# A change to a kernel

A Trainium2 kernel in Tile. Each change is traced through the code before it is run; then its result is given, and at the end why.

## The inputs

From the reference program:

~~~python
kernel_name = 'mk_conv_attn_hybrid_d4_conv_nhwc128_9c205d'
~~~

The reference program's inputs, by name, type and shape:

~~~text
x: float32 [8, 56, 56, 128]
L0_conv_w_in: float32 [128, 128]
L0_conv_b_in: float32 [128]
L0_conv_dw_w: float32 [128, 1, 3, 3]
L0_conv_dw_b: float32 [128]
L0_conv_bn_g: float32 [128]
L0_conv_bn_b: float32 [128]
L0_conv_bn_m: float32 [128]
L0_conv_bn_v: float32 [128]
L0_conv_w_off: float32 [128, 72]
L0_conv_b_off: float32 [72]
L0_conv_w_msk: float32 [128, 36]
L0_conv_b_msk: float32 [36]
L0_conv_w_out: float32 [128, 128]
L0_conv_b_out: float32 [128]
L0_conv_ln1_g: float32 [128]
L0_conv_ln1_b: float32 [128]
L0_conv_w_fc1: float32 [128, 512]
L0_conv_b_fc1: float32 [512]
L0_conv_w_fc2: float32 [512, 128]
L0_conv_b_fc2: float32 [128]
L0_conv_ln2_g: float32 [128]
L0_conv_ln2_b: float32 [128]
L0_conv_gamma1: float32 [128]
L0_conv_gamma2: float32 [128]
L2_attn_W_k: float32 [128, 128]
L2_attn_W_q: float32 [128, 128]
L2_attn_W_v: float32 [128, 128]
L2_attn_W_o: float32 [128, 128]
L2_ffn_gate_w: float32 [64, 128]
L2_ffn_gate_b: float32 [64]
L2_ffn_weight1: float32 [64, 129, 512]
L2_ffn_weight2: float32 [64, 513, 128]
L3_attn_w_in: float32 [384, 128]
L3_attn_w_out: float32 [128, 128]
L3_attn_b_out: float32 [128]
L3_attn_ln_w: float32 [128]
L3_ffn_gate_w: float32 [64, 128]
L3_ffn_gate_b: float32 [64]
L3_ffn_weight1: float32 [64, 129, 512]
L3_ffn_weight2: float32 [64, 513, 128]
~~~

## The kernel

This version passes the check below. Parts that the changes do not touch are left out, as marked.

~~~python
from contextlib import ExitStack
import concourse.bass as bass
import concourse.tile as tile
from concourse import mybir
from concourse._compat import with_exitstack
from concourse.masks import make_identity
F32 = mybir.dt.float32
I32 = mybir.dt.int32
U32 = mybir.dt.uint32
AF = mybir.ActivationFunctionType
ALU = mybir.AluOpType
AX = mybir.AxisListType
PSUM = bass.MemoryType.PSUM
DRAM = bass.MemoryType.DRAM
NB, IH, IW, C = 8, 56, 56, 128
S = IH * IW
T = 112
NT = S // T
GT = 4
NG = NT // GT
QC = GT * T
KT = -(-S // 128)
PW = IW + 2
GRP, NP, CG = 4, 9, 32
GP = GRP * NP
NPOS = (PW - 2) * PW + PW - 1
PT = -(-NPOS // 128)
XPAD = PT * 128 + PW + 2
VW = IW + 4
PH, PX, NX = 7, 4, 14
SW = PX + 4
KP = (PH + 4) * SW
R4 = 4 * C
WB, WCOLS, WSTEP, WITER, WEPS = 64, NB * S * C // 64, 9, 5, 0.01
WHALF = WCOLS // 2
HD, DK = 8, 16
H3, D3 = 4, 32
E, HID, EG = 64, 512, 4
AHEAD = 4
# ... lines 40 to 45 stand in the diff
    pass
def make_consts(tc, pool):
    nc = tc.nc
    k = Consts()
    k.ident = pool.tile([128, 128], F32, name="ident")
    make_identity(nc, k.ident)
    k.eps = pool.tile([128, 1], F32, name="eps_col")
    nc.vector.memset(k.eps, EPS)
    k.mhalf = pool.tile([128, 32], F32, name="mhalf")
    nc.vector.memset(k.mhalf, -0.5)
    k.ones = pool.tile([1, 128], F32, name="ones_row")
    nc.vector.memset(k.ones, 1.0)
    k.expert = pool.tile([128, E], F32, name="expert")
    nc.vector.tensor_tensor(k.expert, k.ident[:, :E], k.ident[:, E:], ALU.add)
    return k
def row_bc(nc, pool, ap, parts, name):
    t = pool.tile([parts, ap.shape[-1]], F32, name=name)
    nc.sync.dma_start(t, ap.partition_broadcast(parts))
    return t
def col(nc, pool, ap, name):
    n = ap.shape[0] // 128
    t = pool.tile([128, n], F32, name=name)
    with nc.allow_non_contiguous_dma(reason="a small vector over the partitions"):
        nc.sync.dma_start(t, ap.rearrange("(n p) -> p n", p=128))
    return t
def norm_stats(nc, k, pool, x, n, tag):
    st = pool.tile([T, n, 6], F32, tag=tag + "st", name=tag + "st")
    mv = pool.tile([T, n, 2], F32, tag=tag + "mv", name=tag + "mv")
    rs = pool.tile([T, n], F32, tag=tag + "rs", name=tag + "rs")
    for i in range(n):
        nc.vector.bn_stats(st[:, i], x[:, i])
        nc.vector.bn_aggr(mv[:, i], st[:, i])
    nc.scalar.activation(rs, mv[:, :, 1], AF.Sqrt, bias=k.eps[:T])
    nc.vector.reciprocal(rs, rs)
    return mv, rs
def normalize(nc, out, x, mv, rs, i):
    nc.vector.tensor_scalar(
        out, x, mv[:, i, 0:1], rs[:, i : i + 1], ALU.subtract, ALU.mult
    )
def transpose_group(nc, k, ps, tag, dst, src, copy):
    p = ps.tile([128, GT, T], F32, tag=tag, name="p_tr")
    for i in range(GT):
        nc.tensor.transpose(p[:, i, :], src[:, i, :], k.ident[:T, :T])
    copy(dst, p.rearrange("p a b -> p (a b)"))
def conv_layer(tc, k, x, w, z):
    nc = tc.nc
    n_batch = x.shape[0]
    with ExitStack() as ctx:
        cp = ctx.enter_context(tc.tile_pool(name="l0c", bufs=1))
        dp = ctx.enter_context(tc.tile_pool(name="l0d", bufs=1, space=DRAM))
# ... lines 96 to 98 left out
        q.om = dp.tile([n_batch, T, NT, 3 * GP], F32, name="om_d")
        q.strips = dp.tile([n_batch, NX, VW, SW, C], F32, name="strips")
        q.tab = dp.tile([PT * 128 * GRP, 4 * CG], F32, name="tab")
# ... lines 102 to 125 left out
        with ExitStack() as pre:
            ip = pre.enter_context(tc.tile_pool(name="l0i", bufs=1))
            hp = pre.enter_context(tc.tile_pool(name="l0h", bufs=2))
# ... lines 129 to 153 left out
            rows = q.strips.rearrange("n k y s c -> (n k) y (s c)")
# ... lines 155 to 164 left out
            for i in range(2):
                xp = ip.tile([C, PW, PW], F32, name=f"xp{i}")
                nc.gpsimd.memset(xp, 0.0)
                images.append(xp)
            for n in range(n_batch):
# ... lines 170 to 173 left out
                xp = images[n % 2]
# ... lines 175 to 207 left out
                acc = hp.tile([C, IH, IW], F32, name="acc")
# ... lines 209 to 258 left out
        taken = nc.values_load(near[0:1, 0:1], min_val=0, max_val=1)
# ... lines 260 to 275 left out
def advance(gens, n=1):
    for g in list(gens[:n]):
        try:
            next(g)
        except StopIteration:
            gens.remove(g)
def sample_near(tc, k, q, n_batch):
    nc = tc.nc
    with ExitStack() as ctx:
        bp = ctx.enter_context(tc.tile_pool(name="snb", bufs=1))
        op = ctx.enter_context(tc.tile_pool(name="sno", bufs=1))
        xp = ctx.enter_context(tc.tile_pool(name="snx", bufs=3))
        hp = ctx.enter_context(tc.tile_pool(name="snh", bufs=1))
        rp = ctx.enter_context(tc.tile_pool(name="snr", bufs=2))
        wp = ctx.enter_context(tc.tile_pool(name="snw", bufs=2))
# ... lines 291 to 293 left out
        WS = KP * GRP + SW * GRP - (PX - 1) * GRP
# ... lines 295 to 301 left out
        def weights(n):
            nc.gpsimd.memset(windows[:, :, :, : 5 * GRP], 0.0)
            for r0 in range(0, PH, 2):
# ... lines 305 to 328 left out
                for p in range(NP):
                    i, j = p // 3, p % 3
                    pr = rp.tile([T, 2 * PX, 3, 3 * GRP], F32, name="pr")[:, : n_r * PX]
# ... lines 332 to 341 left out
        def turn(t):
            first = t * WS - (t // PX * SW + t % PX) * GRP
# ... lines 344 to 374 left out
        def finish(n, r, xt, zt):
            p = ps.tile([C, QC], F32, tag="m", name="p_y")
            nc.tensor.matmul(
                p,
                q.w_out,
                smp[:, r * GT : (r + 1) * GT].rearrange("p t a -> p (t a)"),
                start=True,
                stop=True,
            )
            yT = wp.tile([C, QC], F32, name="yT")
            nc.scalar.activation(yT, p, AF.Identity, bias=q.b_out)
            yield from mlp(tc, k, q, wp, ps, n, r, yT, xt, zt)
# ... lines 387 to 413 left out
    st = wp.tile([T, GT, 6], F32, name="st")
    mv = wp.tile([T, GT, 2], F32, name="mv")
    rs = wp.tile([T, GT], F32, name="rs")
# ... lines 417 to 477 left out
        bp = ctx.enter_context(tc.tile_pool(name="sab", bufs=1))
        wp = ctx.enter_context(tc.tile_pool(name="saw", bufs=1))
# ... lines 480 to 482 left out
        with tc.tile_pool(name="sac", bufs=1) as tp:
            corner_table(tc, k, q, x, n, tp, ps)
        with tc.tile_pool(name="saa", bufs=1) as tp:
# ... lines 486 to 526 left out
def corner_table(tc, k, q, x, n, bp, ps):
# ... lines 528 to 532 left out
    xp = bp.tile([C, XPAD], F32, name="xp")
# ... lines 534 to 552 left out
    for i in range(PT):
# ... lines 554 to 567 left out
        src = p.rearrange("p c (g d) -> p g c d", g=GRP)
# ... lines 569 to 579 left out
def corners(tc, q, n, bp, idx, wt):
# ... lines 581 to 589 left out
    py = bp.tile([T, 1], F32, name="py")
# ... lines 591 to 619 left out
    at = bp.tile([T, 2, NT, GP], F32, name="at")
# ... lines 621 to 632 left out
    low = bp.tile([T, 2, NT, GP], F32, name="low")
# ... lines 634 to 660 left out
def whiten_layer(tc, k, z, y):
    nc = tc.nc
    n_half = -(-WCOLS // WSTEP) // 2
    first = (0, -WHALF % WSTEP)
# ... lines 665 to 668 left out
    with ExitStack() as ctx:
        bp = ctx.enter_context(tc.tile_pool(name="l1b", bufs=1))
        wp = ctx.enter_context(tc.tile_pool(name="l1w", bufs=3))
# ... lines 672 to 686 left out
        for h in range(2):
            rows = slice(h * WB, (h + 1) * WB)
# ... lines 689 to 730 left out
        sq = bp.tile([WB, WB], F32, name="sq")
# ... lines 732 to 749 left out
        zm = k.ident[:WB, :WB]
        for _ in range(WITER):
# ... lines 752 to 765 left out
        both = bp.tile([2 * WB, 2 * WB], F32, name="both")
        nc.vector.memset(both, 0.0)
        nc.vector.tensor_copy(both[:WB, :WB], dm)
        p = ps2.tile([2 * WB, WB], F32, tag="ns", name="p_low")
        nc.tensor.matmul(p[WB:], k.ident[:WB, :WB], dm, start=True, stop=True)
        nc.vector.tensor_copy(both[WB:, WB:], p[WB:])
        for c in range(0, WHALF, WC):
            nc.vector.tensor_scalar(
                x[:, c : c + WC], x[:, c : c + WC], mean, None, ALU.subtract
            )
            o = wp.tile([2 * WB, WC], F32, name="o")
            for i in range(0, WC, 512):
                p = ps.tile([2 * WB, 512], F32, tag="m", name="p_o")
                nc.tensor.matmul(
                    p, both, x[:, c + i : c + i + 512], start=True, stop=True
# ... lines 781 to 783 left out
                else:
                    nc.scalar.copy(o[:, i : i + 512], p)
            for h in range(2):
                nc.sync.dma_start(
                    yf[:, h * WHALF + c : h * WHALF + c + WC],
                    o[h * WB : (h + 1) * WB],
                )
def load_tokens(nc, dst, src):
    nc.sync.dma_start(dst, src.rearrange("(t p) c -> p t c", p=T))
def norm_and_transpose(nc, k, pool, ps, tag, x, xn, xT):
    mv, rs = norm_stats(nc, k, pool, x, NT, "nt")
    for t in range(NT):
        normalize(nc, xn[:, t], x[:, t], mv, rs, t)
    for g in range(NG):
        transpose_group(
            nc,
            k,
            ps,
            tag,
            xT[:, g * QC : (g + 1) * QC],
            xn[:, g * GT : (g + 1) * GT],
            nc.scalar.copy if g % 2 else nc.vector.tensor_copy,
# ... lines 806 to 812 stand in the diff
        cp = ctx.enter_context(tc.tile_pool(name="akc", bufs=1))
        bp = ctx.enter_context(tc.tile_pool(name="akb", bufs=2))
        ps = ctx.enter_context(tc.tile_pool(name="akp", bufs=6, space=PSUM))
        vas = []
        for i in range(2):
            va = cp.tile([128, 2, KT, 4, 32], F32, name=f"va{i}")
            nc.gpsimd.memset(va, 0.0)
            nc.gpsimd.memset(va[:, :, : KT - 1, :, DK : DK + 1], 1.0)
            nc.gpsimd.memset(va[: S - 128 * (KT - 1), :, KT - 1, :, DK : DK + 1], 1.0)
            vas.append(va)
        tops = cp.tile([128, n_b], F32, name="tops")
        wk = w.wk.rearrange("p h d -> p (h d)")
        for n in range(n_b):
# ... lines 826 to 831 stand in the diff
                nc.vector.bn_stats(st[:, i], t_sb[:, i])
                nc.vector.bn_aggr(mv[:, i], st[:, i])
            rs = rsqrt(nc, k, bp, mv, NT)
            xT = bp.tile([C, S], F32, name="xT")
            for g in range(NG):
                xn = bp.tile([T, GT, C], F32, name="xn")
                for i in range(GT):
                    normalize(nc, xn[:, i], t_sb[:, g * GT + i], mv, rs, g * GT + i)
                transpose_group(
                    nc, k, ps, "m", xT[:, g * QC : (g + 1) * QC], xn, nc.scalar.copy
                )
            kT = bp.tile([128, 2, S], F32, name="kT", bufs=1)
            for g in range(2):
                for c in range(NG):
                    cols = slice(c * QC, (c + 1) * QC)
                    p = ps.tile([128, QC], F32, tag="m", name="p_h")
                    nc.tensor.matmul(
                        p, wk[:, g * 128 : (g + 1) * 128], xT[:, cols], start=True, stop=True
                    )
                    if c % 2:
                        nc.scalar.activation(
                            kT[:, g, cols], p, AF.Identity, bias=w.one16, scale=DK**-0.25
                        )
                    else:
                        nc.vector.tensor_scalar(
                            kT[:, g, cols], p, DK**-0.25, w.one16, ALU.mult, ALU.add
                        )
                nc.sync.dma_start(kT_out[n, g], kT[:, g])
            va = vas[n % 2]
            for t, m in key_tiles():
                p = ps.tile([128, 2, 4, DK], F32, tag="m", name="p_v")
                nc.tensor.matmul(
                    p[:m].rearrange("p g j d -> p (g j d)"),
                    xT[:, t * 128 : t * 128 + m],
# ... lines 866 to 869 left out
                if t % 2:
                    nc.scalar.copy(va[:m, :, t, :, :DK], p[:m])
                else:
                    nc.vector.tensor_copy(va[:m, :, t, :, :DK], p[:m])
            for g in range(2):
                nc.sync.dma_start(va_out[n, g], va[:, g].rearrange("p t j d -> p (t j d)"))
            sq = bp.tile([128, 2 * KT * 4, DK], F32, name="sq", bufs=1)
            v = va.rearrange("p g t j d -> p (g t j) d")[:, :, :DK]
            nc.gpsimd.tensor_tensor(sq, v, v, ALU.mult)
            top = bp.tile([128, 2 * KT * 4], F32, name="top")
            nc.vector.tensor_reduce(top, sq, AX.X, ALU.add)
            nc.vector.tensor_reduce(tops[:, n : n + 1], top, AX.X, ALU.max)
        col = cp.tile([128, 1], F32, name="top_c")
        nc.vector.tensor_reduce(col, tops, AX.X, ALU.max)
        p = ps.tile([1, 128], F32, tag="m", name="p_tc")
        nc.tensor.transpose(p, col, k.ident)
        one = cp.tile([1, 1], F32, name="top_1")
        nc.vector.tensor_reduce(one, p, AX.X, ALU.max)
        p = ps.tile([128, 1], F32, tag="m", name="p_low")
        nc.tensor.matmul(p, k.ones, one, start=True, stop=True)
        nc.vector.tensor_scalar(low, p, -(DK**-0.5), None, ALU.mult)
        nc.vector.tensor_scalar(small, low[:1], -SMALL, None, ALU.is_ge)
        nc.vector.tensor_scalar(low, low, 1.0, None, ALU.subtract)
        nc.vector.tensor_tensor(low, low, w.one16, ALU.mult)
def rsqrt(nc, k, pool, mv, n):
    m = mv.shape[0]
    rs = pool.tile([m, n], F32, name="rs")
# ... lines 897 to 1026 stand in the diff
    nc = tc.nc
    n_b = yv.shape[1]
    with tc.For_i(0, n_b) as n:
        with tc.tile_pool(name="tok1", bufs=1) as tp:
            t = tp.tile([T, NT, C], F32, name="t")
            for h in range(2):
                nc.sync.dma_start(t[h * IW : (h + 1) * IW], yv[h, n])
            with ExitStack() as ctx:
                bp = ctx.enter_context(tc.tile_pool(name="aab", bufs=1))
                wp = ctx.enter_context(tc.tile_pool(name="aaw", bufs=2))
                att = bp.tile([T, NT, C], F32, name="att")
                for g in range(2):
                    attention_any(tc, k, w, kT_in[n, g], va_in[n, g], att, g)
                psm = ctx.enter_context(tc.tile_pool(name="aam", bufs=2, space=PSUM))
                for g in range(NG):
                    tiles = slice(g * GT, (g + 1) * GT)
                    aT = wp.tile([C, QC], F32, name="aT")
                    transpose_group(nc, k, psm, "m", aT, att[:, tiles], nc.scalar.copy)
                    p = psm.tile([T, GT, C], F32, tag="m", name="p_o")
                    for i in range(GT):
                        nc.tensor.matmul(
                            p[:, i], aT[:, i * T : (i + 1) * T], w.wo, start=True, stop=True
                        )
                    nc.vector.tensor_tensor(t[:, tiles], t[:, tiles], p, ALU.add)
            nc.sync.dma_start(t_g[n].rearrange("(t p) c -> p t c", p=T), t)
    with ExitStack() as ctx:
        bp = ctx.enter_context(tc.tile_pool(name="arb", bufs=1))
        wp = ctx.enter_context(tc.tile_pool(name="arw", bufs=2))
        ps = ctx.enter_context(tc.tile_pool(name="arp", bufs=4, space=PSUM))
        for n in range(n_b):
            t = bp.tile([T, NT, C], F32, name="t")
            load_tokens(nc, t, t_g[n])
            nc.sync.dma_start(t_out[n].rearrange("(t p) c -> p t c", p=T), t)
            xT = bp.tile([C, S], F32, name="xT")
            norm_and_transpose(nc, k, wp, ps, "m", t, t, xT)
            pr = bp.tile([E, S], F32, name="pr")
            for c in range(NG):
                cols = slice(c * QC, (c + 1) * QC)
                p = ps.tile([E, QC], F32, tag="m", name="p_g")
                nc.tensor.matmul(p, gate_w, xT[:, cols], start=True, stop=True)
                nc.vector.tensor_scalar(pr[:, cols], p, gate_b, None, ALU.add)
            for _ in choose(nc, k, wp, ps, pr, t_out[n], routes[n], pooled[:, n]):
                pass
def divide(nc, k, wp, psm, av_sb, att, g, c):
    p = psm.tile([T, GT, 4, 32], F32, tag="m", name="p_av")
    for i in range(GT):
        nc.tensor.transpose(
            p[:, i].rearrange("p j d -> p (j d)"),
            av_sb[:, i * T : (i + 1) * T],
            k.ident,
        )
    r = wp.tile([T, GT, 4], F32, name="r")
    nc.vector.reciprocal(r, p[:, :, :, DK])
    nc.vector.tensor_tensor(
        att[:, c * GT : (c + 1) * GT, 64 * g : 64 * g + 64].rearrange(
            "p i (j d) -> p i j d", j=4
        ),
        p[:, :, :, :DK],
        r.unsqueeze(3).to_broadcast([T, GT, 4, DK]),
        ALU.mult,
    )
def attention_any(tc, k, w, kT_in, va_in, att, g):
    nc = tc.nc
    with ExitStack() as ctx:
        bp = ctx.enter_context(tc.tile_pool(name="anb", bufs=1))
        wp = ctx.enter_context(tc.tile_pool(name="anw", bufs=3))
        pss = ctx.enter_context(tc.tile_pool(name="ans", bufs=2, space=PSUM))
        psa = ctx.enter_context(tc.tile_pool(name="ana", bufs=2, space=PSUM))
        psm = ctx.enter_context(tc.tile_pool(name="anm", bufs=2, space=PSUM))
        kT = bp.tile([128, S], F32, name="kT")
        nc.sync.dma_start(kT, kT_in)
        va = bp.tile([128, KT, 4, 32], F32, name="va")
# ... lines 1099 to 1105 left out
        for t in range(NT):
            for j in range(4):
                rows = slice(32 * j, 32 * j + DK)
# ... lines 1109 to 1139 left out
        for c in range(NG):
            av = psa.tile([128, QC], F32, tag="av", name="av")
            for t, m in key_tiles():
                for jj in range(2):
                    s = pss.tile([128, 2, 512], F32, tag="s", name="p_s")
                    for u in range(2):
                        rows = slice(32 * (2 * jj + u), 32 * (2 * jj + u) + 32)
# ... lines 1147 to 1164 left out
            av_sb = wp.tile([128, QC], F32, name="av_sb")
            nc.vector.tensor_copy(av_sb, av)
            divide(nc, k, wp, psm, av_sb, att, g, c)
def choose(nc, k, wp, ps, pr, t_in, route, pooled):
# ... lines 1169 to 1171 left out
    at = wp.tile([E, TOP], U32, name="at")
# ... lines 1173 to 1198 left out
    for _ in range(4):
        yield
    rows = wp.tile([128, NC], I32, name="rows")
# ... lines 1202 to 1205 left out
    for _ in range(4):
        yield
    st = wp.tile([128, NC, 6], F32, name="cst")
    mv = wp.tile([128, NC, 2], F32, name="cmv")
# ... lines 1210 to 1212 left out
    rs = rsqrt(nc, k, wp, mv, NC)
# ... lines 1214 to 1233 left out
class Spread:
    def __init__(self, tc, pool, n_b):
# ... lines 1236 to 1238 left out
        self.rows = pool.tile([128, n_b, NC], I32, name="s_r")
    def prepare(self, tc, n, wp, route, t_in, first):
# ... lines 1241 to 1247 left out
        rows = wp.tile([128, NC], I32, name="rows")
# ... lines 1249 to 1259 left out
                out = wp.tile([128, TOP * E], F32, name="same")
# ... lines 1261 to 1267 left out
    def run(self, tc, oe_in, dest):
        nc = tc.nc
        n_b = oe_in.shape[0]
# ... lines 1271 to 1273 left out
        with tc.tile_pool(name="spp", bufs=4, space=PSUM) as ps:
            for n in range(n_b):
                p = ps.tile([128, NC, C], F32, name="p_s")
# ... lines 1277 to 1295 left out
class Experts:
# ... lines 1297 to 1317 left out
    def run(self, k, pooled, out):
        tc = self.tc
        nc = tc.nc
        n_b = pooled.shape[1]
        with ExitStack() as ctx:
            cp = ctx.enter_context(tc.tile_pool(name="exc", bufs=1))
# ... lines 1324 to 1331 left out
            for q in range(n_q):
                w1, w2 = loaded[q]
                p = ps.tile([128, HID], F32, tag="h", name="p_h")
                rows = [p[32 * j : 32 * j + 32] for j in range(EG)]
# ... lines 1336 to 1383 left out
def context_sums(tc, k, w, t_in, xT_out, tot, den):
    nc = tc.nc
    n_b = len(t_in)
    with ExitStack() as ctx:
        cp = ctx.enter_context(tc.tile_pool(name="csc", bufs=1))
        bp = ctx.enter_context(tc.tile_pool(name="csb", bufs=3))
        wp = ctx.enter_context(tc.tile_pool(name="csw", bufs=3))
# ... lines 1391 to 1393 left out
        def group(n, g):
# ... lines 1395 to 1400 left out
            rs, mv = group_stats(nc, k, wp, t)
            yield
            ms = minus_mean(nc, wp, rs, mv)
            xn = wp.tile([T, GT, C], F32, name="xn", bufs=6)
            scale_shift(nc, xn, t, rs, ms)
            yield
            xT = wp.tile([C, QC], F32, name="xT")
# ... lines 1408 to 1441 left out
def group_stats(nc, k, pool, x):
    st = pool.tile([T, GT, 6], F32, name="st")
    mv = pool.tile([T, GT, 2], F32, name="mv")
# ... lines 1445 to 1457 left out
def context_weights(tc, k, w, pool, tot, den):
    nc = tc.nc
    cw = pool.tile([C, C], F32, name="cw")
    with ExitStack() as ctx:
        bp = ctx.enter_context(tc.tile_pool(name="cwb", bufs=1))
# ... lines 1463 to 1465 left out
        sums = bp.tile([C, C], F32, name="sums")
# ... lines 1467 to 1492 left out
def query_bound(tc, k, w, w_in, low, small):
    nc = tc.nc
    with ExitStack() as ctx:
        bp = ctx.enter_context(tc.tile_pool(name="qbb", bufs=1))
# ... lines 1497 to 1499 left out
        sq = bp.tile([C, C], F32, name="sq")
# ... lines 1501 to 1515 left out
def linear_layer(tc, k, w, low, cw, t_in, xT_in, t_out, out, gate_w, gate_b, routes, pooled):
    nc = tc.nc
    n_b = pooled.shape[1]
    G = GT * H3
    with ExitStack() as ctx:
        bp = ctx.enter_context(tc.tile_pool(name="llb", bufs=2))
        wp = ctx.enter_context(tc.tile_pool(name="llw", bufs=3))
        ps = ctx.enter_context(tc.tile_pool(name="llp", bufs=8, space=PSUM))
        st_of = {}
        def group(n, g):
            if g == 0:
                t = bp.tile([T, NT, C], F32, name="t")
                load_tokens(nc, t, t_in[n])
                pr = bp.tile([E, S], F32, name="pr")
                st_of[n] = t, pr
            t, pr = st_of[n]
            t = t[:, g * GT : (g + 1) * GT]
            xT = wp.tile([C, QC], F32, name="xT")
# ... lines 1534 to 1565 left out
            sq = wp.tile([T, GT], F32, name="sq")
# ... lines 1567 to 1570 left out
            rs = wp.tile([T, GT], F32, name="rs")
            nc.vector.tensor_scalar(rs, sq, 1.0 / C, EPS, ALU.mult, ALU.add)
            nc.gpsimd.tensor_tensor(rs, rs, k.mhalf[:T, :GT], ALU.pow)
            yield
            for i in range(GT):
                nc.vector.scalar_tensor_tensor(
                    y[:, i], p[:, i], rs[:, i : i + 1], w.ln_w, ALU.mult, ALU.mult
# ... lines 1578 to 1580 left out
            rs, mv = group_stats(nc, k, wp, t)
            yield
            ms = minus_mean(nc, wp, rs, mv)
            xn = wp.tile([T, GT, C], F32, name="xn")
            scale_shift(nc, xn, t, rs, ms)
            if g == NG - 1:
                for d in (t_out[n], out[n]):
# ... lines 1588 to 1590 left out
            transpose_group(nc, k, ps, "m", nT, xn, nc.scalar.copy)
            yield
            p = ps.tile([E, QC], F32, tag="m", name="p_g")
            nc.tensor.matmul(p, gate_w, nT, start=True, stop=True)
            nc.scalar.activation(
                pr[:, g * QC : (g + 1) * QC], p, AF.Identity, bias=gate_b
            )
            if g == NG - 1:
                yield from choose(nc, k, wp, ps, pr, t_out[n], routes[n], pooled[:, n])
        pipeline([group(n, g) for n in range(n_b) for g in range(NG)], 1)
def transposed(nc, k, pool, ps, ap, name):
    m = ap.shape[0] // 128
# ... lines 1603 to 1605 left out
    for i in range(m):
        p = ps.tile([128, 128], F32, tag="tr", name="p_tr")
        nc.tensor.transpose(p, raw[:, i], k.ident)
        nc.vector.tensor_copy(t[:, i * 128 : (i + 1) * 128], p)
    return t
def gate_weights(nc, k, pool, ps, gate_w, gate_b, name):
    raw = pool.tile([E, C], F32, name=name + "_raw")
    nc.sync.dma_start(raw, gate_w)
    p = ps.tile([C, E], F32, tag="tr", name="p_tr")
    nc.tensor.transpose(p, raw, k.ident[:E, :E])
    t = pool.tile([C, E], F32, name=name)
    nc.vector.tensor_copy(t, p)
    b = pool.tile([E, 1], F32, name=name + "_b")
    with nc.allow_non_contiguous_dma(reason="one bias on each partition"):
        nc.sync.dma_start(b, gate_b.unsqueeze(1))
    return t, b
def token_layers(tc, k, a, y, out):
    nc = tc.nc
    n_b = out.shape[0]
    with ExitStack() as ctx:
        cp = ctx.enter_context(tc.tile_pool(name="tlc", bufs=1))
        dp = ctx.enter_context(tc.tile_pool(name="tld", bufs=1, space=DRAM))
# ... lines 1628 to 1633 stand in the diff
        routes = [
            [dp.tile([2, TOP, E], F32, name=f"route{i}_{n}") for n in range(n_b)]
            for i in range(2)
        ]
        oe_d = [dp.tile([n_b, E, C], F32, name=f"oe_d{i}") for i in range(2)]
        w = Consts()
        with tc.tile_pool(name="tlp", bufs=2, space=PSUM) as ps:
            wkT = transposed(nc, k, cp, ps, a["L2_attn_W_k"], "wkT")
            w.wk = cp.tile([C, HD, 32], F32, name="wk")
            nc.vector.memset(w.wk, 0.0)
            nc.vector.tensor_copy(
                w.wk[:, :, :DK], wkT.rearrange("p (h d) -> p h d", h=HD)
            )
            w.wv = wkT
            w.wo = transposed(nc, k, cp, ps, a["L2_attn_W_o"], "wo")
            w.w_in = transposed(nc, k, cp, ps, a["L3_attn_w_in"], "w_in")
            w.w_out = transposed(nc, k, cp, ps, a["L3_attn_w_out"], "w_out")
            gates = [
                gate_weights(
                    nc, k, cp, ps, a[f"L{i}_ffn_gate_w"], a[f"L{i}_ffn_gate_b"], f"gate{i}"
                )
                for i in (2, 3)
            ]
        w.b_out = row_bc(nc, cp, a["L3_attn_b_out"], C, "b_out")
        w.ln_w = row_bc(nc, cp, a["L3_attn_ln_w"], T, "ln_w")
        w.one16 = cp.tile([128, 1], F32, name="one16")
        nc.vector.tensor_reduce(w.one16, k.ident[:, DK::32], AX.X, ALU.add)
# ... lines 1661 to 1679 stand in the diff
        den = mp.tile([C, 1], F32, name="den")
        context_sums(tc, k, w, t_a, xT_d, tot, den)
        with tc.tile_pool(name="ex3", bufs=AHEAD) as xp:
            ex = Experts(tc, xp, a["L3_ffn_weight1"], a["L3_ffn_weight2"], AHEAD)
            cw = context_weights(tc, k, w, mp, tot, den)
            dest = (cw, t_a, xT_d, t_c, out, *gates[1], routes[1], pooled[1])
            taken = nc.values_load(small3[0:1, 0:1], min_val=0, max_val=1)
            with tc.If(taken > 0) as both:
                linear_layer(tc, k, w, low3, *dest)
            with both.Else():
                linear_layer(tc, k, w, None, *dest)
            flat = out.rearrange("n s c -> (n s) c")
            firsts = [n * S for n in range(n_b)]
            run_experts(
                tc, k, ex, pooled[1], oe_d[1], routes[1], t_c, firsts, [flat] * n_b
            )
def run_experts(tc, k, ex, pooled, oe, routes, t_in, firsts, dests):
    with ExitStack() as ctx:
        sp = ctx.enter_context(tc.tile_pool(name="rxs", bufs=1))
        wp = ctx.enter_context(tc.tile_pool(name="rxw", bufs=3))
        spread = Spread(tc, sp, len(t_in))
        todo = [
            spread.prepare(tc, n, wp, routes[n], t_in[n], firsts[n])
            for n in range(len(t_in))
        ]
        for _ in ex.run(k, pooled, oe):
            advance(todo, 2)
        while todo:
            advance(todo, 2)
        spread.run(tc, oe, lambda n: dests[n][:, :])
@with_exitstack
def conv_attn_hybrid_kernel(ctx, tc, a, out):
    cp = ctx.enter_context(tc.tile_pool(name="const", bufs=1))
    dp = ctx.enter_context(tc.tile_pool(name="between", bufs=1, space=DRAM))
    n_b = a["x"].shape[0]
    k = make_consts(tc, cp)
    z = dp.tile([IH, n_b, IW, C], F32, name="z")
    y = dp.tile([IH, n_b, IW, C], F32, name="y")
# ... lines 1718 to 1726 left out
_FFN = ["gate_w", "gate_b", "weight1", "weight2"]
# ... lines 1728 to 1735 left out
_OUT = ((NB, IH, IW, C), "float32")
def kernel(**inputs):
# ... lines 1738 to 1748 left out
    shape, dtype = _OUT
# ... lines 1750 to 1756 left out
~~~

## The check

Each version is built for the chip and then run in the instruction-level simulator with its race detector on. The run must end, and the outputs must be finite and agree with the reference within bounds. A version can fail by a data race, a semaphore race, a deadlock, NaN or inf, wrong values, a read of memory that it has not written, or a refusal by the build. The simulator fills memory that was never written with NaN and refuses most reads of bytes that still belong to an earlier tile. Tile gives a tile its slot at its first write; tiles of one tag take their slots in the order in which the code first writes them, while other ready work may be reordered; a deadlock over slots is found when the kernel is built.

## Change 1, to the kernel above

~~~diff
--- before.py
+++ after.py
@@ -40,6 +40,9 @@
 EPS = 1e-5
 TOP = 8
 NC = TOP * E // 128
+QB, NQ = 384, 8
+KB = QB // 128
+LAG = 6
 SMALL = 60.0
 SMALL3 = 40.0
 class Consts:
@@ -806,7 +809,7 @@
         )
 def key_tiles():
     return [(t, min(128, S - 128 * t)) for t in range(KT)]
-def attention_keys(tc, k, w, yv, kT_out, va_out, low, small):
+def attention_keys(tc, k, w, yv, tok, kT_out, va_out, low, small):
     nc = tc.nc
     n_b = yv.shape[1]
     with ExitStack() as ctx:
@@ -826,6 +829,7 @@
             t_sb = bp.tile([T, NT, C], F32, name="t")
             for h in range(2):
                 nc.sync.dma_start(t_sb[h * IW : (h + 1) * IW], yv[h, n])
+            nc.sync.dma_start(tok[n].rearrange("(t p) c -> p t c", p=T), t_sb)
             mv = bp.tile([T, NT, 2], F32, name="mv")
             st = bp.tile([T, NT, 6], F32, name="st")
             for i in range(NT):
@@ -897,130 +901,286 @@
     nc.vector.tensor_scalar(rs, mv[:, :, 1], EPS, None, ALU.add)
     nc.gpsimd.tensor_tensor(rs, rs, k.mhalf[:m, :n], ALU.pow)
     return rs
-def attend(tc, k, w, low, yv, kT_in, va_in, t_out, gate_w, gate_b, routes, pooled):
+def query_blocks():
+    tiles = key_tiles()
+    ends = [KB * b for b in range(NQ)] + [KT]
+    return [
+        (128 * a, min(128 * b, S) - 128 * a, tiles[a:b]) for a, b in zip(ends, ends[1:])
+    ]
+def attend(tc, k, w, low, tok, kT_in, va_in, t_out, gate_w, gate_b, routes, pooled):
     nc = tc.nc
-    n_b = yv.shape[1]
+    n_b = len(tok)
+    blocks = query_blocks()
+    last = NQ - 1
     with ExitStack() as ctx:
-        kp = ctx.enter_context(tc.tile_pool(name="atk", bufs=2))
+        kp = ctx.enter_context(tc.tile_pool(name="atk", bufs=1))
         bp = ctx.enter_context(tc.tile_pool(name="atb", bufs=1))
-        wp = ctx.enter_context(tc.tile_pool(name="atw", bufs=2))
-        ep = ctx.enter_context(tc.tile_pool(name="ate", bufs=3))
-        psm = ctx.enter_context(tc.tile_pool(name="atm", bufs=3, space=PSUM))
-        pss = ctx.enter_context(tc.tile_pool(name="ats", bufs=2, space=PSUM))
+        wp = ctx.enter_context(tc.tile_pool(name="atw", bufs=1))
+        ep = ctx.enter_context(tc.tile_pool(name="ate", bufs=2))
+        tp = ctx.enter_context(tc.tile_pool(name="att", bufs=2))
+        xp = ctx.enter_context(tc.tile_pool(name="atx", bufs=3))
+        pss = ctx.enter_context(tc.tile_pool(name="ats", bufs=5, space=PSUM))
         psa = ctx.enter_context(tc.tile_pool(name="ata", bufs=1, space=PSUM))
-        ctx.enter_context(tc.manual_schedule(engines={nc.tensor.engine}))
+        psx = ctx.enter_context(tc.tile_pool(name="atp", bufs=1, space=PSUM))
+        psm = ctx.enter_context(tc.tile_pool(name="atm", bufs=1, space=PSUM))
+        ctx.enter_context(
+            tc.manual_schedule(
+                engines={
+                    e.engine for e in (nc.tensor, nc.scalar, nc.vector, nc.gpsimd, nc.sync)
+                }
+            )
+        )
         parts = [(n, g) for n in range(n_b) for g in range(2)]
-        steps = [(n, g, c, t, m) for n, g in parts for c in range(NG) for t, m in key_tiles()]
-        keys, queries, exps, later = {}, {}, {}, []
-        att = bp.tile([T, NT, C], F32, name="att")
+        steps = []
+        for u in range(len(parts)):
+            for b in reversed(range(NQ)):
+                for a in reversed(range(b + 1)):
+                    for i, (_, m) in enumerate(blocks[a][2]):
+                        steps.append((u, b, a, i, m))
+                if b != last:
+                    steps.append((u, b, NQ, 0, S - 128 * (KT - 1)))
+        keys, queries, exps, squares, sums = {}, {}, {}, {}, {}
+        jobs, adds, later = [], [], []
+        att = bp.tile([128, KT, C], F32, name="att")
         pr = bp.tile([E, S], F32, name="pr")
-        def load_keys(n, g):
-            kT = kp.tile([128, S], F32, name="kT")
-            nc.sync.dma_start(kT, kT_in[n, g])
-            va = kp.tile([128, KT, 4, 32], F32, name="va")
-            nc.sync.dma_start(va.rearrange("p t j d -> p (t j d)"), va_in[n, g])
-            keys[n, g] = kT, va
-        def make_queries(n, g, c):
-            q = wp.tile([128, QC], F32, name="q", bufs=3)
-            nc.vector.tensor_scalar(
-                q, keys[n, g][0][:, c * QC : (c + 1) * QC], low, None, ALU.add
+        acc = [bp.tile([128, w_], F32, name=f"acc{b}") for b, (_, w_, _) in enumerate(blocks)]
+        done = [0] * NQ
+        def load_keys(u, b):
+            first, width, tiles = (blocks + [(S - 64, 64, [0])])[b]
+            n, g = parts[u]
+            bufs = 2 if b == NQ else 1
+            kT = kp.tile([128, width], F32, name=f"kT{b}", bufs=bufs)
+            nc.sync.dma_start(kT, kT_in[n, g, :, first : first + width])
+            va = kp.tile([128, len(tiles), 4, 32], F32, name=f"va{b}", bufs=bufs)
+            nc.sync.dma_start(
+                va.rearrange("p t j d -> p (t j d)"),
+                va_in[n, g, :, first : first + 128 * len(tiles)],
             )
-            queries[n, g, c] = q
-        def scores(n, g, c, t, m):
-            kT, q = keys[n, g][0], queries[n, g, c]
-            ss = [psm.tile([128, QC], F32, tag="m", name="p_s") for _ in range(2)]
-            s2 = pss.tile([128, 2, 512], F32, name="p_s2")
-            ss += [s2[:, 0, :QC], s2[:, 1, :QC]]
+            keys[u, b] = kT, va
+        def by_square(a):
+            return a[:, :QB].rearrange("p (k s i) -> p s k i", s=4, i=32)
+        def in_order(a):
+            return a[:, :QB].rearrange("p (s k i) -> p s k i", s=4, i=32)
+        def make_queries(u, b):
+            kT, width = keys[u, b][0], blocks[b][1]
+            q = wp.tile([128, QB + 64], F32, name="q", bufs=2)
+            nc.vector.tensor_scalar(in_order(q), by_square(kT), low, None, ALU.add)
+            if width > QB:
+                nc.vector.tensor_scalar(q[:, QB:width], kT[:, QB:], low, None, ALU.add)
+            queries[u, b] = q
+        def scores(u, b, a, i, m):
+            kT, q, width = keys[u, a][0], queries[u, b], blocks[b][1]
+            e = ep.tile([128, 4, QB + 64], F32, name="e")
+            ss = [pss.tile([128, 512], F32, tag="s", name="p_s") for _ in range(4)]
             for j in range(4):
                 rows = slice(32 * j, 32 * j + 32)
                 nc.tensor.matmul(
-                    ss[j][:m],
-                    kT[rows, t * 128 : t * 128 + m],
-                    q[rows],
+                    ss[j][:m, :width],
+                    kT[rows, 128 * i : 128 * i + m],
+                    q[rows, :width],
                     start=True,
                     stop=True,
                 )
-            e = ep.tile([128, 4, QC], F32, name="e")
-            for j in range(2):
-                nc.scalar.activation(e[:m, j], ss[j][:m], AF.Exp)
-            nc.scalar.activation(e[:m, 2:], s2[:m, :, :QC], AF.Exp)
-            exps[n, g, c, t] = e
-        def finish(n, g, c, av_sb):
-            tiles = slice(c * GT, (c + 1) * GT)
-            divide(nc, k, wp, psm, av_sb, att, g, c)
+            for j in range(4):
+                nc.scalar.activation(e[:m, j, :width], ss[j][:m, :width], AF.Exp)
+            exps[u, b, a, i] = e
+        def transpose_squares(u, b, a, i):
+            if i == 0:
+                squares[u, b, a] = tp.tile([128, 4, KB, 4, KB * 32], F32, name="sq")
+            sq = squares[u, b, a]
+            for j in (0, 2):
+                nc.vector.transpose(
+                    sq[:, :, i, j : j + 2].rearrange("p s j c -> p j s c"),
+                    exps[u, b, a, i][:, j : j + 2, :QB].rearrange(
+                        "p j (s c) -> p j s c", s=4
+                    ),
+                )
+        def move_squares(u, b, a):
+            sq = squares.pop((u, b, a)).rearrange("p s a j c -> p s (a j c)")
+            x = xp.tile([128, 4, KB * 4 * KB * 32], F32, name="x")
+            for r in range(4):
+                for src in (0, 2, 1, 3):
+                    dst = (src + r) % 4
+                    nc.sync.dma_start(
+                        x[32 * dst : 32 * dst + 32, src], sq[32 * src : 32 * src + 32, dst]
+                    )
+            jobs.append([u, b, a, x.rearrange("p s (a f) -> p (s a) f", a=KB), 0])
+        def weigh(av, u, b, i, m, e, start, stop):
+            for j in range(4):
+                out = av[32 * j : 32 * j + 32]
+                if len(e[j].shape) == 3:
+                    out = out.rearrange("p (a i) -> p a i", i=32)
+                nc.tensor.matmul(out, keys[u, b][1][:m, i, j, :], e[j], start=start, stop=stop)
+        def from_squares():
+            u, b, a, x, i = jobs[0]
+            if i == 0:
+                sums[0] = psx.tile([128, QB], F32, tag="x", name="avx")
+            e = [x[:, :, (KB * j + i) * 32 : (KB * j + i) * 32 + 32] for j in range(4)]
+            weigh(sums[0], u, b, i, 128, e, i == 0, i == KB - 1)
+            jobs[0][4] += 1
+            if i == KB - 1:
+                jobs.pop(0)
+                take(u, a, sums[0])
+        def take(u, b, av):
+            width = blocks[b][1]
+            to = acc[b]
+            if done[b]:
+                to = wp.tile([128, QB], F32, name="more", bufs=2)
+                nc.scalar.copy(to, av[:, :QB])
+                adds.append((b, to))
+            else:
+                nc.scalar.copy(by_square(to), in_order(av))
+                if width > QB:
+                    nc.scalar.copy(to[:, QB:], av[:, QB:width])
+            done[b] += 1
+            if done[b] == NQ - b:
+                adds.append((b, u))
+        def add():
+            while adds:
+                b, more = adds.pop(0)
+                if isinstance(more, int):
+                    later.append(finish(*parts[more], b))
+                else:
+                    to = by_square(acc[b])
+                    nc.vector.tensor_tensor(to, to, in_order(more), ALU.add)
+        def finish(n, g, b):
+            first, width, tiles = blocks[b]
+            spans = [(128, slice(0, KB), slice(first, first + QB))]
+            if width > QB:
+                spans.append((64, slice(KB, KB + 1), slice(first + QB, first + width)))
+            here = att[:, KB * b : KB * b + len(tiles)]
+            p = psm.tile([128, KB + 1, 4, 32], F32, tag="m", name="p_av")
+            for i, (_, m) in enumerate(tiles):
+                nc.tensor.transpose(
+                    p[:m, i].rearrange("p j d -> p (j d)"),
+                    acc[b][:, 128 * i : 128 * i + m],
+                    k.ident,
+                )
+            done[b] = 0
+            r = wp.tile([128, KB + 1, 4], F32, name="r", bufs=2)
+            for m, i, _ in spans:
+                nc.vector.reciprocal(r[:m, i], p[:m, i, :, DK])
+                nc.vector.tensor_tensor(
+                    here[:m, i, 64 * g : 64 * g + 64].rearrange("p i (j d) -> p i j d", j=4),
+                    p[:m, i, :, :DK],
+                    r[:m, i].unsqueeze(3).to_broadcast([m, i.stop - i.start, 4, DK]),
+                    ALU.mult,
+                )
             yield
             if g == 0:
                 return
-            t_sb = wp.tile([T, GT, C], F32, name="t")
-            for h in range(2):
-                nc.sync.dma_start(t_sb[h * IW : (h + 1) * IW], yv[h, n, :, tiles, :])
-            aT = wp.tile([C, QC], F32, name="aT")
-            transpose_group(nc, k, psm, "m", aT, att[:, tiles], nc.vector.tensor_copy)
-            yield
-            p = psm.tile([T, GT, C], F32, tag="m", name="p_o")
-            for i in range(GT):
+            t_sb = wp.tile([128, KB + 1, C], F32, name="t", bufs=2)
+            for m, i, s in spans:
+                nc.sync.dma_start(
+                    t_sb[:m, i], tok[n][s].rearrange("(t p) c -> p t c", p=m)
+                )
+            aT = wp.tile([C, QB + 64], F32, name="aT")
+            p = psm.tile([C, 512], F32, tag="m", name="p_tr")
+            for i, (_, m) in enumerate(tiles):
+                nc.tensor.transpose(
+                    p[:, 128 * i : 128 * i + m], here[:m, i], k.ident[:m, :m]
+                )
+            nc.vector.tensor_copy(aT[:, :width], p[:, :width])
+            yield
+            p = psm.tile([128, KB + 1, C], F32, tag="m", name="p_o")
+            for i, (_, m) in enumerate(tiles):
                 nc.tensor.matmul(
-                    p[:, i], aT[:, i * T : (i + 1) * T], w.wo, start=True, stop=True
-                )
-            nc.vector.tensor_tensor(t_sb, t_sb, p, ALU.add)
-            nc.sync.dma_start(
-                t_out[n].rearrange("(t p) c -> p t c", p=T)[:, tiles], t_sb
+                    p[:m, i], aT[:, 128 * i : 128 * i + m], w.wo, start=True, stop=True
+                )
+            st = wp.tile([128, KB + 1, 6], F32, name="st")
+            mv = wp.tile([128, KB + 1, 2], F32, name="mv")
+            rs = wp.tile([128, KB + 1], F32, name="rs")
+            for m, i, s in spans:
+                nc.vector.tensor_tensor(t_sb[:m, i], t_sb[:m, i], p[:m, i], ALU.add)
+                nc.sync.dma_start(
+                    t_out[n][s].rearrange("(t p) c -> p t c", p=m), t_sb[:m, i]
+                )
+                for c in range(i.start, i.stop):
+                    nc.vector.bn_stats(st[:m, c], t_sb[:m, c])
+                    nc.vector.bn_aggr(mv[:m, c], st[:m, c])
+                nc.vector.tensor_scalar(rs[:m, i], mv[:m, i, 1], EPS, None, ALU.add)
+                nc.gpsimd.tensor_tensor(
+                    rs[:m, i], rs[:m, i], k.mhalf[:m, : i.stop - i.start], ALU.pow
+                )
+            yield
+            xn = wp.tile([128, KB + 1, C], F32, name="xn")
+            for i, (_, m) in enumerate(tiles):
+                nc.vector.tensor_scalar(
+                    xn[:m, i],
+                    t_sb[:m, i],
+                    mv[:m, i, 0:1],
+                    rs[:m, i : i + 1],
+                    ALU.subtract,
+                    ALU.mult,
+                )
+            yield
+            xT = wp.tile([C, QB + 64], F32, name="xT")
+            p = psm.tile([C, 512], F32, tag="m", name="p_tr")
+            for i, (_, m) in enumerate(tiles):
+                nc.tensor.transpose(p[:, 128 * i : 128 * i + m], xn[:m, i], k.ident[:m, :m])
+            nc.vector.tensor_copy(xT[:, :width], p[:, :width])
+            yield
+            p = psm.tile([E, 512], F32, tag="m", name="p_g")
+            nc.tensor.matmul(p[:, :width], gate_w, xT[:, :width], start=True, stop=True)
+            nc.vector.tensor_scalar(
+                pr[:, first : first + width], p[:, :width], gate_b, None, ALU.add
             )
-            st = wp.tile([T, GT, 6], F32, name="st")
-            mv = wp.tile([T, GT, 2], F32, name="mv")
-            for i in range(GT):
-                nc.vector.bn_stats(st[:, i], t_sb[:, i])
-                nc.vector.bn_aggr(mv[:, i], st[:, i])
-            rs = rsqrt(nc, k, wp, mv, GT)
-            yield
-            xn = wp.tile([T, GT, C], F32, name="xn")
-            for i in range(GT):
-                normalize(nc, xn[:, i], t_sb[:, i], mv, rs, i)
-            yield
-            xT = wp.tile([C, QC], F32, name="xT")
-            transpose_group(nc, k, psm, "m", xT, xn, nc.vector.tensor_copy)
-            yield
-            p = psm.tile([E, QC], F32, tag="m", name="p_g")
-            nc.tensor.matmul(p, gate_w, xT, start=True, stop=True)
-            nc.vector.tensor_scalar(
-                pr[:, c * QC : (c + 1) * QC], p, gate_b, None, ALU.add
-            )
-            yield
-            if c == NG - 1:
+            yield
+            ready.append(n)
+            if ready.count(n) == NQ:
                 yield from choose(nc, k, wp, psm, pr, t_out[n], routes[n], pooled[:, n])
-        load_keys(*parts[0])
-        make_queries(0, 0, 0)
+        ready = []
+        loads = [(u, b) for u in range(1, len(parts)) for b in reversed(range(NQ + 1))]
+        def reload():
+            while loads:
+                u, b = loads[0]
+                if b < NQ and (u - 1, b) not in used or any(j[:2] == [u - 1, b] for j in jobs):
+                    return
+                load_keys(*loads.pop(0))
+        used = set()
+        for b in reversed(range(NQ + 1)):
+            load_keys(0, b)
+        make_queries(0, last)
         scores(*steps[0])
         av = None
-        for i, (n, g, c, t, m) in enumerate(steps):
-            if c == 0 and t == 0:
-                u = parts.index((n, g)) + 1
-                if u < len(parts):
-                    load_keys(*parts[u])
-            if t == KT // 2:
-                u = i + KT
-                if u < len(steps):
-                    make_queries(*steps[u][:3])
+        for i, (u, b, a, c, m) in enumerate(steps):
             if i + 1 < len(steps):
                 scores(*steps[i + 1])
-            if t == 0:
+            if a < b:
+                transpose_squares(u, b, a, c)
+            add()
+            if i % 2:
                 advance(later)
-                av = psa.tile([128, QC], F32, tag="av", name="av")
-            e = exps.pop((n, g, c, t))
-            for j in range(4):
-                nc.tensor.matmul(
-                    av[32 * j : 32 * j + 32, :],
-                    keys[n, g][1][:m, t, j, :],
-                    e[:m, j, :],
-                    start=(t == 0),
-                    stop=(t == KT - 1),
-                )
-            if t == KT - 1:
-                av_sb = wp.tile([128, QC], F32, name="av_sb")
-                nc.vector.tensor_copy(av_sb, av)
-                later.append(finish(n, g, c, av_sb))
-            elif t % 2:
-                advance(later)
+            if i + 3 < len(steps) and steps[i + 3][:2] != steps[i + 2][:2]:
+                make_queries(*steps[i + 3][:2])
+            opens = i == 0 or steps[i - 1][:2] != (u, b)
+            closes = i + 1 == len(steps) or steps[i + 1][:2] != (u, b)
+            if opens:
+                av = psa.tile([128, 512], F32, tag="av", name="av")
+            e = exps.pop((u, b, a, c))
+            width = blocks[b][1]
+            weigh(
+                av[:, :width],
+                u,
+                a,
+                c,
+                m,
+                [e[:m, j, :width] for j in range(4)],
+                opens,
+                closes,
+            )
+            if closes:
+                take(u, b, av)
+                used.add((u, b))
+            waiting = sum(KB - j[4] for j in jobs)
+            if waiting > LAG or (jobs and i + 1 == len(steps)):
+                from_squares()
+            if a < b and c == KB - 1:
+                move_squares(u, b, a)
+            reload()
+        while jobs:
+            from_squares()
+        add()
         while later:
             advance(later)
 def attend_any(tc, k, w, yv, kT_in, va_in, t_out, gate_w, gate_b, routes, pooled, t_g):
@@ -1628,6 +1788,7 @@
         t_a = [dp.tile([S, C], F32, name=f"t_a{n}") for n in range(n_b)]
         t_c = [dp.tile([S, C], F32, name=f"t_c{n}") for n in range(n_b)]
         t_g = dp.tile([n_b, S, C], F32, name="t_g")
+        tok = [dp.tile([S, C], F32, name=f"tok{n}") for n in range(n_b)]
         kT_d = dp.tile([n_b, 2, 128, S], F32, name="kT_d")
         va_d = dp.tile([n_b, 2, 128, KT * 128], F32, name="va_d")
         xT_d = dp.tile([n_b, C, S], F32, name="xT_d")
@@ -1661,19 +1822,19 @@
         yv = y.rearrange("(t a) n w c -> a n w t c", a=2)
         low = cp.tile([128, 1], F32, name="low")
         small = cp.tile([1, 1], I32, name="small")
-        attention_keys(tc, k, w, yv, kT_d, va_d, low, small)
+        attention_keys(tc, k, w, yv, tok, kT_d, va_d, low, small)
         pooled = [cp.tile([C, n_b, E], F32, name=f"pooled{i}") for i in range(2)]
         low3 = cp.tile([128, 1], F32, name="low3")
         small3 = cp.tile([1, 1], I32, name="small3")
         query_bound(tc, k, w, a["L3_attn_w_in"], low3, small3)
-        with tc.tile_pool(name="ex2", bufs=AHEAD - 1) as xp:
-            ex = Experts(tc, xp, a["L2_ffn_weight1"], a["L2_ffn_weight2"], AHEAD - 1)
-            dest = (t_a, *gates[0], routes[0], pooled[0])
-            taken = nc.values_load(small[0:1, 0:1], min_val=0, max_val=1)
-            with tc.If(taken > 0) as both:
-                attend(tc, k, w, low, yv, kT_d, va_d, *dest)
-            with both.Else():
-                attend_any(tc, k, w, yv, kT_d, va_d, *dest, t_g)
+        dest = (t_a, *gates[0], routes[0], pooled[0])
+        taken = nc.values_load(small[0:1, 0:1], min_val=0, max_val=1)
+        with tc.If(taken > 0) as both:
+            attend(tc, k, w, low, tok, kT_d, va_d, *dest)
+        with both.Else():
+            attend_any(tc, k, w, yv, kT_d, va_d, *dest, t_g)
+        with tc.tile_pool(name="ex2", bufs=AHEAD) as xp:
+            ex = Experts(tc, xp, a["L2_ffn_weight1"], a["L2_ffn_weight2"], AHEAD)
             run_experts(tc, k, ex, pooled[0], oe_d[0], routes[0], t_a, [0] * n_b, t_a)
         mp = ctx.enter_context(tc.tile_pool(name="tlm", bufs=1))
         tot = mp.tile([C, C], F32, name="tot")
~~~

### Trace

1. The hunks, in order.
   - Constants: QB=384, NQ=8, KB=3, LAG=6.
   - `attention_keys`: new argument `tok` and one DMA from `t_sb` to it.
   - `attend` rewritten: block-sized key tiles, PSUM pools 5+1+1+1, manual order on five engines, DVE transposes `sq`, DMA moves into `x`, `acc`/`more` sums, a new `finish`, and gated reloads.
   - `token_layers`: `tok` DRAM tiles added. The `ex2` pool now opens after the If, with 4 bufs.

2. Blocks. S=3136, KT=25. `ends` = 0,3,…,21,25. Blocks 0..6 have width 384 and 3 tiles. Block 7 has first=2688, width 448 and 4 tiles, the last with m=64. The extra key block 8 is (3072,64,[0]). Its `va_in` slice is 3072:3200, and KT*128=3200, so it is in bounds.

3. Is every (key, query) pair counted once? Direct steps cover keys a<=b for queries b. The mirrored jobs give keys b to queries a, but only 384 of block 7's keys. The missing 64 keys come from `steps.append((u, b, NQ, 0, 64))` for b≠7. The 64 extra queries are inside width 448 of the direct steps. Block b gets 1+(7-b)=8-b takes, which matches `done[b] == NQ - b`. The mirror needs symmetric scores. `low` is nonzero only on the `one16` rows, where kT holds 1, so it adds a constant per head. This closes.

4. Does the layout return to order? `q` column s*96+k*32+x is query k*128+s*32+x. The 32x32 transpose gives sq[32P+x, s, i, j, k*32+y] = e of key i*128+32P+y and that query. The DMA `x[32*dst.., src]` from `sq[32*src.., dst]` puts query row 32s+x on its own partition, with P as the free index. The regrouping `(s a) f` has f=384=(j,k,y), and `(KB*j+i)*32` selects head j and query tile i. The 12x32 output columns are (P, key tile, y), which is exactly `in_order`. `take` copies to `by_square(to)`. Values agree. The tile holds 3*4*96=1152 elements per s, equal to `KB * 4 * KB * 32`.

5. PSUM. `pss` 5, `psa` 1, `psx` 1 and `psm` 1 make 8 banks. p_av is 4*128*4=2048 B, one bank. The four score matmuls use different row tiles, and each has its own `p_s` tile, so the row-tile collision in the Trainium skill's PSUM page is avoided. The four `weigh` outputs sit in separate 32-partition quadrants, so `start` of one leaves the others' bits alone. `av` and `avx` are different banks, so interleaved groups do not clear each other.

6. Slots of `x` (3) and `sq` (2). A move leaves waiting=9 at most. The next three steps take it to 8, 7, 6, and the third pops a job before the next move. At most three jobs exist, each with an `x`. `sq` is popped at its move, so two suffice. `e` has 2: scores(i+1) is issued while e(i) is live and e(i-1) is already consumed.

7. Can key tiles be overwritten early, or be missing? At the end of a part, (2,0) and (1,0) remain with waiting=6. In the next part the move of (7,6) at index 6 leads to the pop of (2,0) at index 9. Key 2's reload was held by `any(j[:2] == [u - 1, b] ...)` and goes out there. It is needed by scores issued at index 15. (1,0) pops at index 12, and key 1 is needed at index 18. For block 7, `used.add` precedes `move_squares(u,7,0)`, but `reload()` runs after both and sees the job. Block 8 has two slots, and its second reload waits behind (u+1,0). This closes.

8. Is `done[b] = 0` reached before the next part's first take? A part has 25+22+19+16+13+10+7+4=116 steps. For g=1 a finish takes seven advances, 14 steps. Starts are about 25, 47, 66, 82, 96, 110, 124 and 138. The next part's first take for block 0 is the (7,0) job at about index 36, step 152, after 138. Block 1 is taken near 149, after 124. Block 6 is near 131, long after 47. The margin for block 0 is thin but positive. The later g=0 part has finishes of two advances, which absorbs `choose`; its own number of yields is partly left out.

9. `more` has 2 bufs. In the loop `add()` drains it every step, and at most two takes fall in one step. At the end, the last direct take, (2,0) and (1,0) produce three `more` tiles before the final `add()`. Does the third ACT copy deadlock? It waits for the first DVE add. That add needs only copy one and earlier DVE work, none of which waits on copy three. Manual order is per engine, so there is no cycle. The finish entry is appended after the third add entry, so the sum is complete.

10. `q` has 2 bufs: made at step i for i+3, with its scores issued at i+2. Only the previous q is still live.

11. Who writes `tok`? `t_sb` holds token t*112+h*56+w, and the DMA `(t p)` with p=112 writes it so. Reads use slices of 384 as 3x128, then 64. All 3136 rows are written before `attend`. `att` and `pr` are shared across n, but the finish queue is serial and `choose` runs inside it.

12. SBUF per partition, in bytes. `kp`: 10752+1792+512+10752+2048+1024=26880. `bp`: 12800+12544+12544=37888. `wp` named here is about 16656. `e` 14336, `sq` 36864, `x` 55296. The sum is 187920 of about 208 KiB. Outer constants, weights and `pooled` are roughly 15 to 16 KB. About 9 KB stays for `choose`, whose tiles are left out, so the total cannot be formed. `ex2` no longer coexists with them.

13. Operands. `nc.vector.transpose` has SBUF on both sides, fp32, with runs of 96=3*32 and three free dims. `pow` on gpsimd is SBUF only. The DVE ops have at most one PSUM input each, all starting at partition 0. For `psm` with one buffer, `finish` reads each `p` before making the next. `choose` with one buffer and `wp` at bufs=1 is partly unseen. It used only tag "m" before, since that layout already filled 8 banks.

14. No printed line fails. The riskiest access is the reuse of key tiles and `acc` across parts. It is closed by the test in `reload()` and by the counts of step 8. What remains is the space and single-buffer use inside `choose`. The forecast is a pass.

Verdict before the run: it passes the check (chance of passing: 73 in 100).

### Result

The version passed the check. It also gave the right result on a Trainium2 chip.

## Why change 1 passed

A near version deadlocked:

~~~text
DeadlockException: Deadlock detected!
Tile kT7_21869 (needed by I-21870, InstDMACopy from kernel.py::952) is waiting for a slot of tag 'kT7' (without tag= or offset=, a tile's tag is its name) of pool 'atk' (bufs=1); all of that tag's slots are held by kT7_20838.
Tile sq_22067 (needed by I-22068, InstStreamTranspose from kernel.py::991) is waiting for a slot of tag 'sq' (without tag= or offset=, a tile's tag is its name) of pool 'att' (bufs=2); all of that tag's slots are held by sq_21886, sq_21976.
[cut]
~~~

From that version to this one:

~~~diff
--- before.py
+++ after.py
@@ -939,5 +939,5 @@
                         steps.append((u, b, a, i, m))
                 if b != last:
-                    steps.append((u, b, last, KB, S - 128 * (KT - 1)))
+                    steps.append((u, b, NQ, 0, S - 128 * (KT - 1)))
         keys, queries, exps, squares, sums = {}, {}, {}, {}, {}
         jobs, adds, later = [], [], []
@@ -947,9 +947,10 @@
         done = [0] * NQ
         def load_keys(u, b):
-            first, width, tiles = blocks[b]
+            first, width, tiles = (blocks + [(S - 64, 64, [0])])[b]
             n, g = parts[u]
-            kT = kp.tile([128, width], F32, name=f"kT{b}")
+            bufs = 2 if b == NQ else 1
+            kT = kp.tile([128, width], F32, name=f"kT{b}", bufs=bufs)
             nc.sync.dma_start(kT, kT_in[n, g, :, first : first + width])
-            va = kp.tile([128, len(tiles), 4, 32], F32, name=f"va{b}")
+            va = kp.tile([128, len(tiles), 4, 32], F32, name=f"va{b}", bufs=bufs)
             nc.sync.dma_start(
                 va.rearrange("p t j d -> p (t j d)"),
@@ -1130,13 +1131,13 @@
                 yield from choose(nc, k, wp, psm, pr, t_out[n], routes[n], pooled[:, n])
         ready = []
-        loads = [(u, b) for u in range(1, len(parts)) for b in reversed(range(NQ))]
+        loads = [(u, b) for u in range(1, len(parts)) for b in reversed(range(NQ + 1))]
         def reload():
             while loads:
                 u, b = loads[0]
-                if (u - 1, b) not in used or any(j[:2] == [u - 1, b] for j in jobs):
+                if b < NQ and (u - 1, b) not in used or any(j[:2] == [u - 1, b] for j in jobs):
                     return
                 load_keys(*loads.pop(0))
         used = set()
-        for b in reversed(range(NQ)):
+        for b in reversed(range(NQ + 1)):
             load_keys(0, b)
         make_queries(0, last)
~~~

The place most exposed is a one-slot key tile reloaded from the manually ordered sync queue. `reload()` may issue `load_keys(1, 7)` once query block 7 is used and no job starts with [0, 7]. By count that is step 36, when the (7,0) job pops.

In the near version the steps `(u, b, last, KB, ...)` still read `kT7` and `va7` at the end of every query block down to 0, first at step 46, and the gate tests none of them. The message fits. The new `kT7` waits for the slot that the old one holds. Likely its DMA then stands on sync ahead of the moves of (6,2) and (6,1), so both `sq` slots stay held and the transpose of (6,0), step 43, waits. The read at 46 is therefore never reached.

Here those steps read block `NQ`, a separate 64-key tile with `bufs=2`, so nothing reads key 7 after its gate opens. (1,8) loads at once into the second slot. (2,8) stands behind (1,0), whose gate opens only after the last step of part 0, the last reader of (0,8).

The rule comes from code and message: a reload in a fixed queue must not stand ahead of work that a remaining reader of its slot depends on. Placing it, in code order, after every such reader is enough if none of those readers depends on anything behind the reload. It is not always needed: the third `more` copy of step 9 precedes the add that frees its slot, and the version passed because that add depends on nothing behind the copy.

The trace in hindsight. Step 7 decided it, with the job-aware gate, the two slots of block 8 and the right pop indices (9 and 12, against scores issued at 15 and 18). It did not spell out that a blocked reload would also stop the moves behind it on sync. Recounted: 116 steps per part, takes at 131, 149 and 152, 26880, 16656 and 187920 bytes. Step 12 guessed the outer tiles, and steps 8, 12 and 13 rested on left-out lines of `choose`. The pass settles the space doubt, the single-buffer `psm` doubt and the three `more` tiles of step 9 for the build.

To carry over. When a one-slot tile is reloaded from a manually ordered queue, list every later reader of the old tile and check that the reload's gate covers each one, since a reload issued too early also stops the DMAs queued behind it.
